# DLRM tower: the top MLP spread over a shifted software-pipeline round, with one pairs buffer per block

A Trainium2 kernel in raw Bass, reviewed for correctness before it was run.

## The reference

~~~python
import numpy as np
import jax
import jax.numpy as jnp
def _softmax(x, axis=-1):
    return jax.nn.softmax(x, axis=axis)
def _gelu(x):
    return jax.nn.gelu(x, approximate=True)
def _silu(x):
    return jax.nn.silu(x)
def _sigmoid(x):
    return jax.nn.sigmoid(x)
def _layernorm(x, axis=-1, eps=1e-05):
    m = jnp.mean(x, axis=axis, keepdims=True)
    v = jnp.var(x, axis=axis, keepdims=True)
    return (x - m) / jnp.sqrt(v + eps)
def _scatter_add(tgt, idx, src, axis=0):
    return tgt.at[idx].add(src)
def _segment_sum(src, seg, n):
    return jax.ops.segment_sum(src, seg, n)
kernel_name = 'mk_dlrm_tower_d1_rec_r8_15f584'
def setup_inputs(seed: int=0):
    np.random.seed(seed)
    _w = jnp.asarray
    def _rec_inputs():
        import jax
        import jax.numpy as jnp
        _tk = jax.random.key(seed)
        dense_ctx = jax.random.normal(jax.random.fold_in(_tk, 190), (512, 16), jnp.float32)
        ids = jnp.stack([jax.random.randint(jax.random.fold_in(_tk, 200 + f), (512,), 0, v, jnp.int32) for f, v in enumerate([1000, 12500, 1250, 1250, 1250, 1000, 12500, 12500, 1000, 1000, 1250, 1250, 12500, 1000, 1250, 12500, 12500, 1000, 1250, 1000, 12500, 12500, 1000, 1250, 1250, 1000, 1250, 1000, 1000, 1000, 1000, 1250])], axis=1)
        tbl_0 = 0.05 * jax.random.normal(jax.random.fold_in(_tk, 500 + 0), (1000, 256), jnp.float32)
        tbl_1 = 0.05 * jax.random.normal(jax.random.fold_in(_tk, 500 + 1), (12500, 256), jnp.float32)
        tbl_2 = 0.05 * jax.random.normal(jax.random.fold_in(_tk, 500 + 2), (1250, 256), jnp.float32)
        tbl_3 = 0.05 * jax.random.normal(jax.random.fold_in(_tk, 500 + 3), (1250, 256), jnp.float32)
        tbl_4 = 0.05 * jax.random.normal(jax.random.fold_in(_tk, 500 + 4), (1250, 256), jnp.float32)
        tbl_5 = 0.05 * jax.random.normal(jax.random.fold_in(_tk, 500 + 5), (1000, 256), jnp.float32)
        tbl_6 = 0.05 * jax.random.normal(jax.random.fold_in(_tk, 500 + 6), (12500, 256), jnp.float32)
        tbl_7 = 0.05 * jax.random.normal(jax.random.fold_in(_tk, 500 + 7), (12500, 256), jnp.float32)
        tbl_8 = 0.05 * jax.random.normal(jax.random.fold_in(_tk, 500 + 8), (1000, 256), jnp.float32)
        tbl_9 = 0.05 * jax.random.normal(jax.random.fold_in(_tk, 500 + 9), (1000, 256), jnp.float32)
        tbl_10 = 0.05 * jax.random.normal(jax.random.fold_in(_tk, 500 + 10), (1250, 256), jnp.float32)
        tbl_11 = 0.05 * jax.random.normal(jax.random.fold_in(_tk, 500 + 11), (1250, 256), jnp.float32)
        tbl_12 = 0.05 * jax.random.normal(jax.random.fold_in(_tk, 500 + 12), (12500, 256), jnp.float32)
        tbl_13 = 0.05 * jax.random.normal(jax.random.fold_in(_tk, 500 + 13), (1000, 256), jnp.float32)
        tbl_14 = 0.05 * jax.random.normal(jax.random.fold_in(_tk, 500 + 14), (1250, 256), jnp.float32)
        tbl_15 = 0.05 * jax.random.normal(jax.random.fold_in(_tk, 500 + 15), (12500, 256), jnp.float32)
        tbl_16 = 0.05 * jax.random.normal(jax.random.fold_in(_tk, 500 + 16), (12500, 256), jnp.float32)
        tbl_17 = 0.05 * jax.random.normal(jax.random.fold_in(_tk, 500 + 17), (1000, 256), jnp.float32)
        tbl_18 = 0.05 * jax.random.normal(jax.random.fold_in(_tk, 500 + 18), (1250, 256), jnp.float32)
        tbl_19 = 0.05 * jax.random.normal(jax.random.fold_in(_tk, 500 + 19), (1000, 256), jnp.float32)
        tbl_20 = 0.05 * jax.random.normal(jax.random.fold_in(_tk, 500 + 20), (12500, 256), jnp.float32)
        tbl_21 = 0.05 * jax.random.normal(jax.random.fold_in(_tk, 500 + 21), (12500, 256), jnp.float32)
        tbl_22 = 0.05 * jax.random.normal(jax.random.fold_in(_tk, 500 + 22), (1000, 256), jnp.float32)
        tbl_23 = 0.05 * jax.random.normal(jax.random.fold_in(_tk, 500 + 23), (1250, 256), jnp.float32)
        tbl_24 = 0.05 * jax.random.normal(jax.random.fold_in(_tk, 500 + 24), (1250, 256), jnp.float32)
        tbl_25 = 0.05 * jax.random.normal(jax.random.fold_in(_tk, 500 + 25), (1000, 256), jnp.float32)
        tbl_26 = 0.05 * jax.random.normal(jax.random.fold_in(_tk, 500 + 26), (1250, 256), jnp.float32)
        tbl_27 = 0.05 * jax.random.normal(jax.random.fold_in(_tk, 500 + 27), (1000, 256), jnp.float32)
        tbl_28 = 0.05 * jax.random.normal(jax.random.fold_in(_tk, 500 + 28), (1000, 256), jnp.float32)
        tbl_29 = 0.05 * jax.random.normal(jax.random.fold_in(_tk, 500 + 29), (1000, 256), jnp.float32)
        tbl_30 = 0.05 * jax.random.normal(jax.random.fold_in(_tk, 500 + 30), (1000, 256), jnp.float32)
        tbl_31 = 0.05 * jax.random.normal(jax.random.fold_in(_tk, 500 + 31), (1250, 256), jnp.float32)
        _rk = jax.random.fold_in(_tk, 7)
        W_top1 = 0.0441942 * jax.random.normal(jax.random.fold_in(_tk, 801), (512, 512), jnp.float32)
        W_top2 = 0.0441942 * jax.random.normal(jax.random.fold_in(_tk, 802), (512, 256), jnp.float32)
        W_top3 = 0.0625 * jax.random.normal(jax.random.fold_in(_tk, 803), (256, 1), jnp.float32)
        b_top1 = jnp.zeros((512,), jnp.float32)
        b_top2 = jnp.zeros((256,), jnp.float32)
        return (dense_ctx, ids, tbl_0, tbl_1, tbl_2, tbl_3, tbl_4, tbl_5, tbl_6, tbl_7, tbl_8, tbl_9, tbl_10, tbl_11, tbl_12, tbl_13, tbl_14, tbl_15, tbl_16, tbl_17, tbl_18, tbl_19, tbl_20, tbl_21, tbl_22, tbl_23, tbl_24, tbl_25, tbl_26, tbl_27, tbl_28, tbl_29, tbl_30, tbl_31, W_top1, b_top1, W_top2, b_top2, W_top3)
    dense_ctx, ids, tbl_0, tbl_1, tbl_2, tbl_3, tbl_4, tbl_5, tbl_6, tbl_7, tbl_8, tbl_9, tbl_10, tbl_11, tbl_12, tbl_13, tbl_14, tbl_15, tbl_16, tbl_17, tbl_18, tbl_19, tbl_20, tbl_21, tbl_22, tbl_23, tbl_24, tbl_25, tbl_26, tbl_27, tbl_28, tbl_29, tbl_30, tbl_31, W_top1, b_top1, W_top2, b_top2, W_top3 = _rec_inputs()
    def _L0_rec_setup():
        import jax, jax.numpy as jnp
        import numpy as np
        B, N, D = (1024, 32, 256)
        key = jax.random.key(seed)
        x = jax.random.normal(key, (B, N, D), dtype=jnp.float32)
        return {'x': x}
    _L0_rec_all = _L0_rec_setup()
    _L0_rec_in = {k: v for k, v in _L0_rec_all.items() if k in ()}
    del _L0_rec_all
    return {'dense_ctx': dense_ctx, 'ids': ids, 'tbl_0': tbl_0, 'tbl_1': tbl_1, 'tbl_2': tbl_2, 'tbl_3': tbl_3, 'tbl_4': tbl_4, 'tbl_5': tbl_5, 'tbl_6': tbl_6, 'tbl_7': tbl_7, 'tbl_8': tbl_8, 'tbl_9': tbl_9, 'tbl_10': tbl_10, 'tbl_11': tbl_11, 'tbl_12': tbl_12, 'tbl_13': tbl_13, 'tbl_14': tbl_14, 'tbl_15': tbl_15, 'tbl_16': tbl_16, 'tbl_17': tbl_17, 'tbl_18': tbl_18, 'tbl_19': tbl_19, 'tbl_20': tbl_20, 'tbl_21': tbl_21, 'tbl_22': tbl_22, 'tbl_23': tbl_23, 'tbl_24': tbl_24, 'tbl_25': tbl_25, 'tbl_26': tbl_26, 'tbl_27': tbl_27, 'tbl_28': tbl_28, 'tbl_29': tbl_29, 'tbl_30': tbl_30, 'tbl_31': tbl_31, 'W_top1': W_top1, 'b_top1': b_top1, 'W_top2': W_top2, 'b_top2': b_top2, 'W_top3': W_top3}
def reference(dense_ctx, ids, tbl_0, tbl_1, tbl_2, tbl_3, tbl_4, tbl_5, tbl_6, tbl_7, tbl_8, tbl_9, tbl_10, tbl_11, tbl_12, tbl_13, tbl_14, tbl_15, tbl_16, tbl_17, tbl_18, tbl_19, tbl_20, tbl_21, tbl_22, tbl_23, tbl_24, tbl_25, tbl_26, tbl_27, tbl_28, tbl_29, tbl_30, tbl_31, W_top1, b_top1, W_top2, b_top2, W_top3):
    import jax
    import jax.numpy as jnp
    def _L0_rec_ref(x):
        import jax, jax.numpy as jnp
        import numpy as np
        B, N, D = (1024, 32, 256)
        b, n, d = x.shape
        iu, ju = jnp.triu_indices(n, k=1)
        dots = jnp.einsum('bnd,bmd->bnm', x, x)
        return dots[:, iu, ju]
    e = jnp.stack([tbl_0[ids[:, 0]], tbl_1[ids[:, 1]], tbl_2[ids[:, 2]], tbl_3[ids[:, 3]], tbl_4[ids[:, 4]], tbl_5[ids[:, 5]], tbl_6[ids[:, 6]], tbl_7[ids[:, 7]], tbl_8[ids[:, 8]], tbl_9[ids[:, 9]], tbl_10[ids[:, 10]], tbl_11[ids[:, 11]], tbl_12[ids[:, 12]], tbl_13[ids[:, 13]], tbl_14[ids[:, 14]], tbl_15[ids[:, 15]], tbl_16[ids[:, 16]], tbl_17[ids[:, 17]], tbl_18[ids[:, 18]], tbl_19[ids[:, 19]], tbl_20[ids[:, 20]], tbl_21[ids[:, 21]], tbl_22[ids[:, 22]], tbl_23[ids[:, 23]], tbl_24[ids[:, 24]], tbl_25[ids[:, 25]], tbl_26[ids[:, 26]], tbl_27[ids[:, 27]], tbl_28[ids[:, 28]], tbl_29[ids[:, 29]], tbl_30[ids[:, 30]], tbl_31[ids[:, 31]]], axis=1)
    z = _L0_rec_ref(e)
    z = z.reshape(z.shape[0], -1)
    h = jnp.concatenate([z, dense_ctx], axis=1)
    h = jnp.maximum(h @ W_top1 + b_top1, 0.0)
    h = jnp.maximum(h @ W_top2 + b_top2, 0.0)
    y = h @ W_top3
    return y
_drawn_inputs = setup_inputs
def setup_inputs(seed=0):
    import zlib
    import numpy as np
    out = dict(_drawn_inputs(seed))
    spreads = {'b_top1': (0.0, 0.1), 'b_top2': (0.0, 0.1)}
    factors = {}
    for name, (base, spread) in spreads.items():
        noise = np.random.default_rng([zlib.crc32(name.encode()), seed]).standard_normal(out[name].shape)
        drawn = base * np.exp(spread * noise) if base else spread * noise
        out[name] = jnp.asarray(drawn.astype(out[name].dtype))
    for name, factor in factors.items():
        out[name] = (out[name] * factor).astype(out[name].dtype)
    return out
~~~

## The kernel before

This version passed the check below.

~~~python
from contextlib import ExitStack
import numpy as np
import concourse.bass as bass
from concourse import mybir
F32 = mybir.dt.float32
F32R = mybir.dt.float32r
I32 = mybir.dt.int32
ALU = mybir.AluOpType
ACT = mybir.ActivationFunctionType
P = 128
Q = 32
QUADS = P // Q
N_FIELDS = 32
LOOKED_UP = 4
GROUP = P // N_FIELDS
BATCH = 8
HALF = BATCH // 2
SAMPLES = BATCH * GROUP
BLOCK = 128
BATCHES = BLOCK // SAMPLES
UNIT = 2
PER_GATHER = P // SAMPLES
GATHERS = (N_FIELDS - LOOKED_UP) // PER_GATHER
FILLS = (GATHERS + 1) // 2
SLOTS = BATCHES * GATHERS
JJ = N_FIELDS // QUADS
ACT_SAMPLES = 1
FILL_BANKS = [f % 3 for f in range(15)] + [1]
RING = 4
def build_tower(nc, table, ids, small_tables, small_ids, chunk_rows, dense, w1, w1d, b1, w2, b2, w3, out):
    D = table.shape[1]
    DC = D // P
    B = out.shape[1]
    NB = B // BLOCK
    NM = NB * BATCHES
    H1, H2 = w1.shape[2], w2.shape[2]
    N1, N2 = H1 // P, H2 // P
    KR, CHUNKS = chunk_rows.shape
    assert N_FIELDS == Q and GROUP == QUADS and DC == 2 and CHUNKS % 2 == 0
    assert FILLS == BATCH // 2 == LOOKED_UP and BATCHES == 2 * UNIT and len(FILL_BANKS) == BATCHES * FILLS
    with ExitStack() as ctx:
        def sb(name, shape, dt=F32):
            return ctx.enter_context(nc.sbuf_tensor(name, shape, dt))
        def bank(name):
            return ctx.enter_context(nc.psum_tensor(name, [P, 512], F32))
        def sem(name):
            return ctx.enter_context(nc.semaphore(name))
        ids_sb = sb("ids_sb", [P, 2, NM * GATHERS], I32)
        row_ids = sb("row_ids", [P, NM * GATHERS], I32)
        ident = sb("ident", [P, P])
        small_ids_sb = sb("small_ids_sb", [KR, LOOKED_UP, B], I32)
        chunk_rows_sb = sb("chunk_rows_sb", [KR, CHUNKS])
        small_sb = sb("small_sb", [KR, 2, CHUNKS, D])
        high = sb("high", [KR, RING, D], F32R)
        low = sb("low", [KR, RING, D], F32R)
        one_hot = sb("one_hot", [KR, RING, B], F32R)
        kept = sb("kept", [P, DC, B, LOOKED_UP])
        rows = sb("rows", [P, SLOTS, D])
        xt = sb("xt", [P, BATCHES, DC, 2, SAMPLES, N_FIELDS], F32R)
        squares = sb("squares", [P, 2, UNIT * BATCH, N_FIELDS])
        pairs = sb("pairs", [P, JJ, BLOCK])
        dense_sb = sb("dense_sb", [dense.shape[0], B])
        w1d_sb = sb("w1d_sb", [dense.shape[0], H1])
        w1_sb = sb("w1_sb", [P, JJ, H1])
        w2_sb = sb("w2_sb", [P, N1, H2])
        w3_sb = sb("w3_sb", [P, N2])
        b1_sb = sb("b1_sb", [P, N1])
        b2_sb = sb("b2_sb", [P, N2])
        h1 = sb("h1", [P, N1, BLOCK])
        h2 = sb("h2", [P, N2, BLOCK])
        y = sb("y", [1, B])
        xt_ps = [bank(f"xt_ps{n}") for n in range(3)]
        dots_ps = [ctx.enter_context(nc.psum_tensor(f"dots_ps{n}", [P, HALF, 2, P], F32)) for n in range(2)]
        found_ps = [[dots_ps[n][:, c * 2:(c + 1) * 2, :, :].rearrange("p g h s -> p (g h s)") for c in range(DC)]
                    for n in range(2)]
        mlp_ps = bank("mlp_ps")
        loop_ps = [mlp_ps[:, n * BLOCK:(n + 1) * BLOCK] for n in range(N1)]
        last_l1_ps = [ps[:, 0:BLOCK] for ps in (*xt_ps, mlp_ps)]
        last_l2_ps = [ps[:, 0:BLOCK] for ps in found_ps[0]]
        last_l3_ps = found_ps[1][0][0:1, 0:BLOCK]
        ids_in = sem("ids_in")
        small_in = [[sem(f"small_in{k}_{c}") for c in range(0, CHUNKS, 2)] for k in range(LOOKED_UP)]
        small_ids_in = [sem(f"small_ids_in{k}") for k in range(LOOKED_UP)]
        chunk_rows_in = sem("chunk_rows_in")
        weights_in = sem("weights_in")
        biases_in = sem("biases_in")
        ident_zeroed = sem("ident_zeroed")
        ident_set = sem("ident_set")
        ids_ready = sem("ids_ready")
        high_ready = sem("high_ready")
        low_ready = sem("low_ready")
        one_hot_ready = sem("one_hot_ready")
        chunk_used = sem("chunk_used")
        found_kept = sem("found_kept")
        gathered = [sem(f"gathered{n}") for n in range(SLOTS)]
        transposed = sem("transposed")
        a_ready = sem("a_ready")
        b_ready = sem("b_ready")
        kept_a_ready = sem("kept_a_ready")
        kept_b_ready = sem("kept_b_ready")
        dots_done = sem("dots_done")
        aa_taken = sem("aa_taken")
        dots_taken = sem("dots_taken")
        moved_act = sem("moved_act")
        moved_dve = sem("moved_dve")
        l1_done = sem("l1_done")
        h1_ready = sem("h1_ready")
        l2_done = sem("l2_done")
        h2_ready = sem("h2_ready")
        l3_done = sem("l3_done")
        y_ready = sem("y_ready")
        stored = sem("stored")
        def earlier(b, n, by):
            return (b, n - by) if n >= by else (b - 1, n - by + BATCHES)
        def xt_fill(n, part, u):
            fields = min(2, GATHERS - 2 * u) * PER_GATHER
            at = 2 * PER_GATHER * u
            return xt[:, n, :, part, :, at:at + fields].rearrange("d c s f -> d c f s"), fields
        def fill_ps(n, u, fields):
            ps = xt_ps[FILL_BANKS[n * FILLS + u]][:]
            return ps.rearrange("d (c f s) -> d c f s", c=DC, s=SAMPLES)[:, :, 0:fields, :]
        def square(n, h, s, product):
            at = (n % UNIT) * BATCH + h * HALF
            return (squares[Q * s:Q * (s + 1), n // UNIT, at:at + HALF, :],
                    dots_ps[h][Q * s:Q * (s + 1), :, product, Q * s:Q * (s + 1)])
        def moves(unit, of):
            todo = []
            for s in (range(ACT_SAMPLES), range(ACT_SAMPLES, GROUP))[of]:
                for q in range(QUADS):
                    col = s * Q + unit * UNIT * BATCH
                    todo.append((pairs[Q * q:Q * (q + 1), :, col:col + UNIT * BATCH],
                                 squares[Q * s:Q * (s + 1), unit, :, JJ * q:JJ * (q + 1)].rearrange("i g j -> i j g")))
            return todo
        block = ctx.enter_context(nc.Block())
        @block.sync
        def _(sp):
            sp.dma_start(ids_sb[:], ids).then_inc(ids_in, 16)
            for k in range(LOOKED_UP):
                if k:
                    sp.dma_start(small_ids_sb[:, k, :],
                                 small_ids[:, k, :].to_broadcast([KR, B])).then_inc(small_ids_in[k], 16)
                if k >= 2:
                    sp.wait_ge(high_ready, (k - 1) * CHUNKS // 2)
                    sp.wait_ge(low_ready, (k - 1) * CHUNKS // 2)
                for c in range(0, CHUNKS, 2):
                    sp.dma_start(small_sb[:, k % 2, c:c + 2, :],
                                 small_tables[k][:, c:c + 2, :]).then_inc(small_in[k][c // 2], 16)
            for to, source in ((b1_sb, b1), (b2_sb, b2), (w3_sb, w3)):
                sp.dma_start(to[:], source).then_inc(biases_in, 16)
            for j in range(JJ):
                sp.dma_start(w1_sb[:, j, :], w1[:, j, :]).then_inc(weights_in, 16)
            sp.dma_start(w1d_sb[:], w1d).then_inc(weights_in, 16)
            sp.dma_start(w2_sb[:], w2).then_inc(weights_in, 16)
            sp.dma_start(dense_sb[:], dense).then_inc(weights_in, 16)
            sp.wait_ge(y_ready, NB)
            sp.dma_start(out, y[:]).then_inc(stored, 16)
            sp.wait_ge(stored, 16)
        @block.gpsimd
        def _(pool):
            nc.gpsimd.memset(ident[:], 0.0).then_inc(ident_zeroed, 1)
            pool.wait_ge(ident_zeroed, 1)
            nc.gpsimd.affine_select(out=ident[:], in_=ident[:], compare_op=ALU.not_equal, fill=1.0, base=0,
                                    pattern=[[-1, P]], channel_multiplier=1).then_inc(ident_set, 1)
            pool.wait_ge(ids_ready, 1)
            for m in range(NM):
                for t in range(GATHERS):
                    slot = m % BATCHES * GATHERS + t
                    if m >= BATCHES and t % 2 == 0:
                        pool.wait_ge(transposed, (m - BATCHES) * FILLS + t // 2 + 1)
                    nc.gpsimd.indirect_dma_start(
                        rows[:, slot, :], None, table,
                        bass.IndirectOffsetOnAxis(ap=row_ids[:, m * GATHERS + t:m * GATHERS + t + 1], axis=0)).then_inc(gathered[slot], 16)
        @block.vector
        def _(dve):
            dve.wait_ge(ids_in, 16)
            nc.vector.tensor_tensor(row_ids[:], ids_sb[:, 0, :], ids_sb[:, 1, :], ALU.add).then_inc(ids_ready, 1)
            def take_b(b, n, u):
                dve.wait_ge(a_ready, b * BATCHES * FILLS + (n * FILLS + u + 1))
                to, fields = xt_fill(n, 1, u)
                nc.vector.tensor_tensor(to, fill_ps(n, u, fields), xt_fill(n, 0, u)[0],
                                        ALU.subtract).then_inc(b_ready, 1)
            def take_kept_b(b, n):
                dve.wait_ge(kept_a_ready, b * BATCHES + (n + 1))
                nc.vector.tensor_tensor(xt[:, n, :, 1, :, N_FIELDS - LOOKED_UP:],
                                        kept[:, :, bass.ds((b * BATCHES + n) * SAMPLES, SAMPLES), :],
                                        xt[:, n, :, 0, :, N_FIELDS - LOOKED_UP:],
                                        ALU.subtract).then_inc(kept_b_ready, 1)
            def take_dots(b, n, h):
                dve.wait_ge(aa_taken, b * BATCHES * 2 + (2 * n + h + 1))
                for s in range(GROUP):
                    to, ab = square(n, h, s, 1)
                    last = nc.vector.tensor_tensor(to, ab, to, ALU.add)
                last.then_inc(dots_taken, 1)
            def move(unit, u):
                todo = moves(unit, 1)
                for to, source in todo[(u - 1) * len(todo) // 3:u * len(todo) // 3]:
                    last = nc.vector.tensor_copy(to, source)
                if u == 3:
                    last.then_inc(moved_dve, 1)
            def step(b, n, first):
                for u in range(FILLS):
                    take_b(b, n, u)
                    if u == 0 and not (first and n < 2):
                        take_dots(*earlier(b, n, 2), 1)
                    if u == 2:
                        take_dots(*earlier(b, n, 1), 0)
                    if u == 3:
                        take_kept_b(b, n)
                    if u == 1 and (n == 3 or n == 1 and not first):
                        dve.wait_ge(dots_taken, b * BATCHES * 2 + 2 * (n - 1))
                    if u == 1 and n == 3 and not first:
                        dve.wait_ge(l1_done, N1 * b)
                    if u and n == 3:
                        move(0, u)
                    if u and n == 1 and not first:
                        move(1, u)
            dve.wait_ge(chunk_rows_in, 16)
            for i in range(LOOKED_UP * CHUNKS):
                k, c = divmod(i, CHUNKS)
                if c == 0:
                    dve.wait_ge(small_ids_in[k], 16)
                if i >= RING:
                    dve.wait_ge(chunk_used, i - RING + 1)
                nc.vector.tensor_scalar(one_hot[:, i % RING, :], small_ids_sb[:, k, :], chunk_rows_sb[:, c:c + 1],
                                        None, ALU.is_equal).then_inc(one_hot_ready, 1)
                if i % 2 == 1:
                    dve.wait_ge(high_ready, (i + 1) // 2)
                    at = (i - 1) % RING
                    nc.vector.tensor_tensor(low[:, at:at + 2, :], small_sb[:, k % 2, c - 1:c + 1, :],
                                            high[:, at:at + 2, :], ALU.subtract).then_inc(low_ready, 1)
                if c == CHUNKS - 1 and k:
                    take_b(0, 0, k - 1)
            take_b(0, 0, FILLS - 1)
            take_kept_b(0, 0)
            for n in range(1, BATCHES):
                step(0, n, True)
            with dve.Fori(1, NB) as b:
                for n in range(BATCHES):
                    step(b, n, False)
            take_dots(NB - 1, BATCHES - 2, 1)
            take_dots(NB - 1, BATCHES - 1, 0)
            take_dots(NB - 1, BATCHES - 1, 1)
            dve.wait_ge(dots_taken, NB * BATCHES * 2)
            for u in range(1, 4):
                move(1, u)
        @block.scalar
        def _(act):
            act.dma_start(small_ids_sb[:, 0, :], small_ids[:, 0, :].to_broadcast([KR, B])).then_inc(small_ids_in[0], 16)
            act.dma_start(chunk_rows_sb[:], chunk_rows).then_inc(chunk_rows_in, 16)
            def keep_found(k):
                act.wait_ge(chunk_used, (k + 1) * CHUNKS)
                for c in range(DC):
                    last = nc.scalar.copy(kept[:, c, :, k], found_ps[k % 2][c])
                last.then_inc(found_kept, 1)
            def take_a(b, n, u):
                act.wait_ge(transposed, b * BATCHES * FILLS + (n * FILLS + u + 1))
                to, fields = xt_fill(n, 0, u)
                nc.scalar.copy(to, fill_ps(n, u, fields)).then_inc(a_ready, 1)
            def take_aa(b, n, h, first):
                act.wait_ge(dots_done, b * BATCHES * 2 + (2 * n + h + 1))
                if h == 0 and n % UNIT == 0 and not first:
                    act.wait_ge(moved_dve, 2 * b + (n // UNIT - 1))
                for s in range(GROUP):
                    to, aa = square(n, h, s, 0)
                    last = nc.scalar.mul(to, aa, 0.5)
                last.then_inc(aa_taken, 1)
            def take_kept_a(b, n):
                nc.scalar.copy(xt[:, n, :, 0, :, N_FIELDS - LOOKED_UP:],
                               kept[:, :, bass.ds((b * BATCHES + n) * SAMPLES, SAMPLES), :]
                               ).then_inc(kept_a_ready, 1)
            def move(unit, part):
                todo = moves(unit, 0)
                for to, source in todo[part * len(todo) // 2:(part + 1) * len(todo) // 2]:
                    last = nc.scalar.copy(to, source)
                if part:
                    last.then_inc(moved_act, 1)
            def relu1(b, banks, n):
                nc.scalar.activation(h1[:, n, :], banks[n], ACT.Relu, bias=b1_sb[:, n:n + 1]).then_inc(h1_ready, 1)
            def relu2(banks, n):
                nc.scalar.activation(h2[:, n, :], banks[n], ACT.Relu, bias=b2_sb[:, n:n + 1]).then_inc(h2_ready, 1)
            def keep_y(b, ps):
                act.wait_ge(l3_done, b + 1)
                nc.scalar.copy(y[:, bass.ds(b * BLOCK, BLOCK)], ps).then_inc(y_ready, 1)
            for k in range(LOOKED_UP):
                for c in range(0, CHUNKS, 2):
                    i = k * CHUNKS + c
                    if i >= RING:
                        act.wait_ge(chunk_used, i + 2 - RING)
                    act.wait_ge(small_in[k][c // 2], 16)
                    nc.scalar.copy(high[:, i % RING:i % RING + 2, :],
                                   small_sb[:, k % 2, c:c + 2, :]).then_inc(high_ready, 1)
                if k:
                    keep_found(k - 1)
                    take_a(0, 0, k - 1)
            keep_found(LOOKED_UP - 1)
            take_a(0, 0, FILLS - 1)
            act.wait_ge(found_kept, LOOKED_UP)
            take_kept_a(0, 0)
            act.wait_ge(biases_in, 48)
            def step(b, n, first):
                for u in range(FILLS):
                    take_a(b, n, u)
                    if u == 0 and not (first and n < 2):
                        take_aa(*earlier(b, n, 2), 1, first)
                    if u == 2:
                        take_aa(*earlier(b, n, 1), 0, first)
                    if u == 1:
                        take_kept_a(b, n)
                    if n == 3 and not first:
                        if u == 0:
                            act.wait_ge(l1_done, N1 * b)
                            for k in range(N1):
                                relu1(b - 1, loop_ps, k)
                        if u == 2:
                            act.wait_ge(l2_done, b)
                            for k in range(N2):
                                relu2(loop_ps, k)
                        if u == 3:
                            keep_y(b - 1, mlp_ps[0:1, 0:BLOCK])
                    if u == 2 and (n == 3 or n == 1 and not first):
                        act.wait_ge(dots_taken, b * BATCHES * 2 + 2 * (n - 1))
                    if u >= 2 and n == 3:
                        move(0, u - 2)
                    if u >= 2 and n == 1 and not first:
                        move(1, u - 2)
            for n in range(1, BATCHES):
                step(0, n, True)
            with act.Fori(1, NB) as b:
                for n in range(BATCHES):
                    step(b, n, False)
            take_aa(NB - 1, BATCHES - 2, 1, False)
            take_aa(NB - 1, BATCHES - 1, 0, False)
            take_aa(NB - 1, BATCHES - 1, 1, False)
            act.wait_ge(dots_taken, NB * BATCHES * 2)
            move(1, 0)
            move(1, 1)
            for k in range(N1):
                act.wait_ge(l1_done, (NB - 1) * N1 + k + 1)
                relu1(NB - 1, last_l1_ps, k)
            act.wait_ge(l2_done, NB)
            for k in range(N2):
                relu2(last_l2_ps, k)
            keep_y(NB - 1, last_l3_ps)
        @block.tensor
        def _(pe):
            def look_up(k):
                if k >= 2:
                    pe.wait_ge(found_kept, k - 1)
                for c in range(CHUNKS):
                    i = k * CHUNKS + c
                    pe.wait_ge(one_hot_ready, i + 1)
                    if c % 2 == 0:
                        pe.wait_ge(high_ready, i // 2 + 1)
                        pe.wait_ge(low_ready, i // 2 + 1)
                    for part in (high, low):
                        for d in range(DC):
                            last = nc.tensor.matmul(
                                found_ps[k % 2][d], part[:, i % RING, d * P:(d + 1) * P], one_hot[:, i % RING, :],
                                start=(c == 0 and part is high), stop=(c == CHUNKS - 1 and part is low))
                    last.then_inc(chunk_used, 1)
            def fill(b, n, u):
                at_fill = n * FILLS + u
                ps = xt_ps[FILL_BANKS[at_fill]]
                if not (isinstance(b, int) and b == 0 and at_fill < 3):
                    last_use = max(f - (f >= at_fill) * len(FILL_BANKS) for f in range(len(FILL_BANKS))
                                   if FILL_BANKS[f] == FILL_BANKS[at_fill])
                    pe.wait_ge(b_ready, b * BATCHES * FILLS + (last_use + 1))
                for t in range(2 * u, min(2 * u + 2, GATHERS)):
                    slot = n * GATHERS + t
                    pe.wait_ge(gathered[slot], 16 * (b + 1))
                    for c in range(DC):
                        at = (2 * c + t % 2) * P
                        last = nc.tensor.transpose(ps[:, at:at + P],
                                                   rows[:, slot, c * P:(c + 1) * P], ident[:])
                last.then_inc(transposed, 1)
            def dots(b, n, u, first):
                h = u // 2
                if u == 0:
                    pe.wait_ge(b_ready, b * BATCHES * FILLS + (n + 1) * FILLS)
                    pe.wait_ge(kept_b_ready, b * BATCHES + (n + 1))
                if u % 2 == 0 and not (first and n == 0):
                    pe.wait_ge(dots_taken, b * BATCHES * 2 + (2 * n + h - 1))
                for g in range(2 * u, 2 * u + 2):
                    for c in range(DC):
                        x = xt[:, n, c, :, g * GROUP:(g + 1) * GROUP, :].rearrange("d h s f -> d h (s f)")
                        last = nc.tensor.matmul(dots_ps[h][:, g % HALF, :, :], x[:, 0, :], x,
                                                start=(c == 0), stop=(c == DC - 1))
                if u % 2 == 1:
                    last.then_inc(dots_done, 1)
            def layer1_chunk(b, n, banks):
                for j in range(JJ):
                    nc.tensor.matmul(banks[n], w1_sb[:, j, n * P:(n + 1) * P], pairs[:, j, :],
                                     start=(j == 0), stop=False)
                nc.tensor.matmul(banks[n], w1d_sb[:, n * P:(n + 1) * P], dense_sb[:, bass.ds(b * BLOCK, BLOCK)],
                                 start=False, stop=True).then_inc(l1_done, 1)
            def layer2(n, k, banks):
                done = nc.tensor.matmul(banks[n], w2_sb[:, k, n * P:(n + 1) * P], h1[:, k, :],
                                        start=(k == 0), stop=(k == N1 - 1))
                if n == N2 - 1 and k == N1 - 1:
                    done.then_inc(l2_done, 1)
            def pairs_complete(b):
                pe.wait_ge(moved_dve, 2 * (b + 1))
                pe.wait_ge(moved_act, 2 * (b + 1))
            def layer3(b, ps):
                for k in range(N2):
                    pe.wait_ge(h2_ready, N2 * b + (k + 1))
                    last = nc.tensor.matmul(ps, w3_sb[:, k:k + 1], h2[:, k, :], start=(k == 0), stop=(k == N2 - 1))
                last.then_inc(l3_done, 1)
            def dots_behind(b, n, u, first):
                if u:
                    dots(*earlier(b, n, 1), u - 1, first)
                elif not (first and n == 1):
                    dots(*earlier(b, n, 2), FILLS - 1, first)
            pe.wait_ge(ident_set, 1)
            for u in range(FILLS):
                look_up(u)
                fill(0, 0, u)
            pe.wait_ge(found_kept, LOOKED_UP)
            for n in range(1, BATCHES):
                for u in range(FILLS):
                    fill(0, n, u)
                    dots_behind(0, n, u, True)
            pe.wait_ge(weights_in, 16 * (JJ + 3))
            pe.wait_ge(biases_in, 48)
            with pe.Fori(1, NB) as b:
                for n in range(BATCHES):
                    for u in range(FILLS):
                        fill(b, n, u)
                        dots_behind(b, n, u, False)
                        if n == 2:
                            if u == 0:
                                pairs_complete(b - 1)
                            layer1_chunk(b - 1, u, loop_ps)
                        if n == 3 and u == 1:
                            pe.wait_ge(h1_ready, N1 * b)
                            for i in range(N2):
                                for k in range(N1):
                                    layer2(i, k, loop_ps)
                        if n == 3 and u == 3:
                            pe.wait_ge(h2_ready, N2 * b)
                            layer3(b - 1, mlp_ps[0:1, 0:BLOCK])
            dots(NB - 1, BATCHES - 2, FILLS - 1, False)
            for u in range(FILLS):
                dots(NB - 1, BATCHES - 1, u, False)
            pe.wait_ge(y_ready, NB - 1)
            pairs_complete(NB - 1)
            for k in range(N1 + 1):
                if k < N1:
                    layer1_chunk(NB - 1, k, last_l1_ps)
                if k:
                    pe.wait_ge(h1_ready, (NB - 1) * N1 + k)
                    for n in range(N2):
                        layer2(n, k - 1, last_l2_ps)
            layer3(NB - 1, last_l3_ps)
def kernel(**inputs):
    import concourse.bacc as bacc
    from concourse.bass_utils import run_bass_kernel_spmd
    a = {k: np.asarray(v) for k, v in inputs.items()}
    ids, dense = a["ids"], a["dense_ctx"]
    B, F = ids.shape
    nb, nm = B // BLOCK, B // SAMPLES
    tables = [a[f"tbl_{f}"] for f in range(F)]
    by_size = sorted(range(F), key=lambda f: -tables[f].shape[0])
    order = sorted(by_size[:F - LOOKED_UP]) + sorted(by_size[F - LOOKED_UP:])
    gathered, looked_up = order[:F - LOOKED_UP], order[F - LOOKED_UP:]
    samples = np.arange(B).reshape(nb, GROUP, B // nb // GROUP).transpose(0, 2, 1).reshape(nm, SAMPLES)
    ids_m = ids[samples]
    per_gather = ids_m[:, :, gathered].reshape(nm, SAMPLES, GATHERS, PER_GATHER).transpose(3, 1, 0, 2)
    first_row = np.cumsum([0] + [tables[f].shape[0] for f in gathered[:-1]]).astype(np.int32)
    base = np.repeat(first_row.reshape(GATHERS, PER_GATHER).T, SAMPLES, axis=0)
    chunks = 8
    n_rows = tables[looked_up[0]].shape[0]
    kr = n_rows // chunks
    assert kr <= P and kr * chunks == n_rows and all(tables[f].shape[0] == n_rows for f in looked_up)
    W1 = a["W_top1"]
    H1 = W1.shape[1]
    row_of = np.zeros((F, F), np.int64)
    iu, ju = np.triu_indices(F, k=1)
    row_of[iu, ju] = row_of[ju, iu] = np.arange(len(iu))
    i, j = np.nonzero(1 - np.eye(F, dtype=np.int64))
    w1 = np.zeros((QUADS, Q, JJ, H1), W1.dtype)
    w1[j // JJ, i, j % JJ] = W1[row_of[np.array(order)[i], np.array(order)[j]]]
    arrays = {
        "table": np.concatenate([tables[f] for f in gathered], axis=0),
        "ids": np.stack([per_gather.reshape(P, -1), np.tile(base, (1, nm))], axis=1),
        "small_tables": np.stack([tables[f].reshape(kr, chunks, -1) for f in looked_up]),
        "small_ids": ids_m[:, :, looked_up].reshape(B, LOOKED_UP).T[None],
        "chunk_rows": np.arange(n_rows, dtype=np.float32).reshape(kr, chunks),
        "dense": dense.T,
        "w1": w1.reshape(P, JJ, H1),
        "w1d": W1[len(iu):],
        "b1": a["b_top1"].reshape(-1, P).T,
        "w2": a["W_top2"].reshape(H1 // P, P, -1).transpose(1, 0, 2),
        "b2": a["b_top2"].reshape(-1, P).T,
        "w3": a["W_top3"].reshape(-1, P).T,
    }
    arrays = {k: np.ascontiguousarray(v) for k, v in arrays.items()}
    nc = bacc.Bacc("TRN2", target_bir_lowering=False, num_devices=1)
    args = [nc.dram_tensor(k, v.shape, mybir.dt.from_np(v.dtype), kind="ExternalInput").ap() for k, v in arrays.items()]
    args.append(nc.dram_tensor("out", (1, B), F32, kind="ExternalOutput").ap())
    build_tower(nc, *args)
    got = run_bass_kernel_spmd(nc, [arrays], core_ids=[0]).results[0]["out"]
    return got.reshape(B, 1)
~~~

## The change

The version rotates the block loop by two batches, so that one trip covers batches 2 and 3 of block b and batches 0 and 1 of block b+1. The MLP of block b−1 is spread over the sixteen fill positions of that trip by the `ROUND` table, with layer 1 cut into half-chunks. `pairs` gets one slot per block, so the moves no longer wait for layer 1 of the previous block, and each move of a unit is spread over four fills. The second-to-last block's layer 1 and first relu ride in the last two steps through `LAST_ROUND`, and the rest of its MLP runs after the final dots.

~~~diff
--- before.py
+++ after.py
@@ -25,8 +25,10 @@
 SLOTS = BATCHES * GATHERS
 JJ = N_FIELDS // QUADS
 ACT_SAMPLES = 1
 FILL_BANKS = [f % 3 for f in range(15)] + [1]
+ROUND = {"layer1": [2, 3, 4, 6, 7, 8, 9, 10], "relu1": 11, "layer2": [13, 14], "relu2": 15, "layer3": 15}
+LAST_ROUND = {"layer1": [2, 2, 3, 3, 4, 4, 5, 5], "relu1": 6, "layer2": [], "relu2": None, "layer3": None}
 RING = 4
 def build_tower(nc, table, ids, small_tables, small_ids, chunk_rows, dense, w1, w1d, b1, w2, b2, w3, out):
     D = table.shape[1]
     DC = D // P
@@ -57,9 +59,9 @@
         kept = sb("kept", [P, DC, B, LOOKED_UP])
         rows = sb("rows", [P, SLOTS, D])
         xt = sb("xt", [P, BATCHES, DC, 2, SAMPLES, N_FIELDS], F32R)
         squares = sb("squares", [P, 2, UNIT * BATCH, N_FIELDS])
-        pairs = sb("pairs", [P, JJ, BLOCK])
+        pairs = sb("pairs", [P, NB, JJ, BLOCK])
         dense_sb = sb("dense_sb", [dense.shape[0], B])
         w1d_sb = sb("w1d_sb", [dense.shape[0], H1])
         w1_sb = sb("w1_sb", [P, JJ, H1])
         w2_sb = sb("w2_sb", [P, N1, H2])
@@ -111,8 +113,12 @@
         y_ready = sem("y_ready")
         stored = sem("stored")
         def earlier(b, n, by):
             return (b, n - by) if n >= by else (b - 1, n - by + BATCHES)
+        def before_first(b):
+            return isinstance(b, int) and b < 0
+        def is_first(b):
+            return isinstance(b, int) and b == 0
         def xt_fill(n, part, u):
             fields = min(2, GATHERS - 2 * u) * PER_GATHER
             at = 2 * PER_GATHER * u
             return xt[:, n, :, part, :, at:at + fields].rearrange("d c s f -> d c f s"), fields
@@ -122,16 +128,20 @@
         def square(n, h, s, product):
             at = (n % UNIT) * BATCH + h * HALF
             return (squares[Q * s:Q * (s + 1), n // UNIT, at:at + HALF, :],
                     dots_ps[h][Q * s:Q * (s + 1), :, product, Q * s:Q * (s + 1)])
-        def moves(unit, of):
+        def unit_to_move(b, n, u):
+            if u == 0:
+                b, n = earlier(b, n, 1)
+            return (b if n == 3 else b - 1, 1 - n // 2, (u - 1) % FILLS) if n % UNIT and not before_first(b if n == 3 else b - 1) else None
+        def moves(b, unit, of, part, parts):
             todo = []
             for s in (range(ACT_SAMPLES), range(ACT_SAMPLES, GROUP))[of]:
                 for q in range(QUADS):
                     col = s * Q + unit * UNIT * BATCH
-                    todo.append((pairs[Q * q:Q * (q + 1), :, col:col + UNIT * BATCH],
-                                 squares[Q * s:Q * (s + 1), unit, :, JJ * q:JJ * (q + 1)].rearrange("i g j -> i j g")))
-            return todo
+                    to = pairs[Q * q:Q * (q + 1), b, :, col:col + UNIT * BATCH]
+                    todo.append((to, squares[Q * s:Q * (s + 1), unit, :, JJ * q:JJ * (q + 1)].rearrange("i g j -> i j g")))
+            return todo[part * len(todo) // parts:(part + 1) * len(todo) // parts]
         block = ctx.enter_context(nc.Block())
         @block.sync
         def _(sp):
             sp.dma_start(ids_sb[:], ids).then_inc(ids_in, 16)
@@ -190,31 +200,26 @@
                 for s in range(GROUP):
                     to, ab = square(n, h, s, 1)
                     last = nc.vector.tensor_tensor(to, ab, to, ALU.add)
                 last.then_inc(dots_taken, 1)
-            def move(unit, u):
-                todo = moves(unit, 1)
-                for to, source in todo[(u - 1) * len(todo) // 3:u * len(todo) // 3]:
+            def move(b, unit, part):
+                if part == 0:
+                    dve.wait_ge(dots_taken, b * BATCHES * 2 + (unit + 1) * UNIT * 2)
+                for to, source in moves(b, unit, 1, part, FILLS):
                     last = nc.vector.tensor_copy(to, source)
-                if u == 3:
+                if part == FILLS - 1:
                     last.then_inc(moved_dve, 1)
-            def step(b, n, first):
+            def step(b, n):
                 for u in range(FILLS):
                     take_b(b, n, u)
-                    if u == 0 and not (first and n < 2):
+                    if u == 0 and not before_first(earlier(b, n, 2)[0]):
                         take_dots(*earlier(b, n, 2), 1)
                     if u == 2:
                         take_dots(*earlier(b, n, 1), 0)
                     if u == 3:
                         take_kept_b(b, n)
-                    if u == 1 and (n == 3 or n == 1 and not first):
-                        dve.wait_ge(dots_taken, b * BATCHES * 2 + 2 * (n - 1))
-                    if u == 1 and n == 3 and not first:
-                        dve.wait_ge(l1_done, N1 * b)
-                    if u and n == 3:
-                        move(0, u)
-                    if u and n == 1 and not first:
-                        move(1, u)
+                    if unit_to_move(b, n, u):
+                        move(*unit_to_move(b, n, u))
             dve.wait_ge(chunk_rows_in, 16)
             for i in range(LOOKED_UP * CHUNKS):
                 k, c = divmod(i, CHUNKS)
                 if c == 0:
@@ -231,19 +236,21 @@
                 if c == CHUNKS - 1 and k:
                     take_b(0, 0, k - 1)
             take_b(0, 0, FILLS - 1)
             take_kept_b(0, 0)
-            for n in range(1, BATCHES):
-                step(0, n, True)
-            with dve.Fori(1, NB) as b:
-                for n in range(BATCHES):
-                    step(b, n, False)
+            for n in range(1, BATCHES + 2):
+                step(n // BATCHES, n % BATCHES)
+            with dve.Fori(1, NB - 1) as b:
+                for n in range(2, BATCHES + 2):
+                    step(b + n // BATCHES, n % BATCHES)
+            step(NB - 1, 2)
+            step(NB - 1, 3)
+            move(NB - 1, 0, FILLS - 1)
             take_dots(NB - 1, BATCHES - 2, 1)
             take_dots(NB - 1, BATCHES - 1, 0)
             take_dots(NB - 1, BATCHES - 1, 1)
-            dve.wait_ge(dots_taken, NB * BATCHES * 2)
-            for u in range(1, 4):
-                move(1, u)
+            for part in range(FILLS):
+                move(NB - 1, 1, part)
         @block.scalar
         def _(act):
             act.dma_start(small_ids_sb[:, 0, :], small_ids[:, 0, :].to_broadcast([KR, B])).then_inc(small_ids_in[0], 16)
             act.dma_start(chunk_rows_sb[:], chunk_rows).then_inc(chunk_rows_in, 16)
@@ -255,11 +262,11 @@
             def take_a(b, n, u):
                 act.wait_ge(transposed, b * BATCHES * FILLS + (n * FILLS + u + 1))
                 to, fields = xt_fill(n, 0, u)
                 nc.scalar.copy(to, fill_ps(n, u, fields)).then_inc(a_ready, 1)
-            def take_aa(b, n, h, first):
+            def take_aa(b, n, h):
                 act.wait_ge(dots_done, b * BATCHES * 2 + (2 * n + h + 1))
-                if h == 0 and n % UNIT == 0 and not first:
+                if h == 0 and n % UNIT == 0 and not is_first(b):
                     act.wait_ge(moved_dve, 2 * b + (n // UNIT - 1))
                 for s in range(GROUP):
                     to, aa = square(n, h, s, 0)
                     last = nc.scalar.mul(to, aa, 0.5)
@@ -267,18 +274,21 @@
             def take_kept_a(b, n):
                 nc.scalar.copy(xt[:, n, :, 0, :, N_FIELDS - LOOKED_UP:],
                                kept[:, :, bass.ds((b * BATCHES + n) * SAMPLES, SAMPLES), :]
                                ).then_inc(kept_a_ready, 1)
-            def move(unit, part):
-                todo = moves(unit, 0)
-                for to, source in todo[part * len(todo) // 2:(part + 1) * len(todo) // 2]:
+            def move(b, unit, part):
+                if part == 1:
+                    act.wait_ge(dots_taken, b * BATCHES * 2 + (unit + 1) * UNIT * 2)
+                for to, source in moves(b, unit, 0, part - 1, FILLS - 1) if part else ():
                     last = nc.scalar.copy(to, source)
-                if part:
+                if part == FILLS - 1:
                     last.then_inc(moved_act, 1)
-            def relu1(b, banks, n):
+            def relu1(banks, n):
                 nc.scalar.activation(h1[:, n, :], banks[n], ACT.Relu, bias=b1_sb[:, n:n + 1]).then_inc(h1_ready, 1)
-            def relu2(banks, n):
-                nc.scalar.activation(h2[:, n, :], banks[n], ACT.Relu, bias=b2_sb[:, n:n + 1]).then_inc(h2_ready, 1)
+            def relu2(b, banks):
+                act.wait_ge(l2_done, b + 1)
+                for n in range(N2):
+                    nc.scalar.activation(h2[:, n, :], banks[n], ACT.Relu, bias=b2_sb[:, n:n + 1]).then_inc(h2_ready, 1)
             def keep_y(b, ps):
                 act.wait_ge(l3_done, b + 1)
                 nc.scalar.copy(y[:, bass.ds(b * BLOCK, BLOCK)], ps).then_inc(y_ready, 1)
             for k in range(LOOKED_UP):
@@ -296,51 +306,48 @@
             take_a(0, 0, FILLS - 1)
             act.wait_ge(found_kept, LOOKED_UP)
             take_kept_a(0, 0)
             act.wait_ge(biases_in, 48)
-            def step(b, n, first):
+            def mlp(b, at, schedule):
+                if at == schedule["relu1"]:
+                    act.wait_ge(l1_done, N1 * (b + 1))
+                    for k in range(N1):
+                        relu1(loop_ps, k)
+                if at == schedule["relu2"]:
+                    relu2(b, loop_ps)
+                    keep_y(b, loop_ps[0][0:1, :])
+            def step(b, n, mlp_block=None, at=0, schedule=None):
                 for u in range(FILLS):
                     take_a(b, n, u)
-                    if u == 0 and not (first and n < 2):
-                        take_aa(*earlier(b, n, 2), 1, first)
+                    if u == 0 and not before_first(earlier(b, n, 2)[0]):
+                        take_aa(*earlier(b, n, 2), 1)
                     if u == 2:
-                        take_aa(*earlier(b, n, 1), 0, first)
+                        take_aa(*earlier(b, n, 1), 0)
                     if u == 1:
                         take_kept_a(b, n)
-                    if n == 3 and not first:
-                        if u == 0:
-                            act.wait_ge(l1_done, N1 * b)
-                            for k in range(N1):
-                                relu1(b - 1, loop_ps, k)
-                        if u == 2:
-                            act.wait_ge(l2_done, b)
-                            for k in range(N2):
-                                relu2(loop_ps, k)
-                        if u == 3:
-                            keep_y(b - 1, mlp_ps[0:1, 0:BLOCK])
-                    if u == 2 and (n == 3 or n == 1 and not first):
-                        act.wait_ge(dots_taken, b * BATCHES * 2 + 2 * (n - 1))
-                    if u >= 2 and n == 3:
-                        move(0, u - 2)
-                    if u >= 2 and n == 1 and not first:
-                        move(1, u - 2)
-            for n in range(1, BATCHES):
-                step(0, n, True)
-            with act.Fori(1, NB) as b:
+                    if schedule:
+                        mlp(mlp_block, at + u, schedule)
+                    if unit_to_move(b, n, u):
+                        move(*unit_to_move(b, n, u))
+            for n in range(1, BATCHES + 2):
+                step(n // BATCHES, n % BATCHES)
+            with act.Fori(1, NB - 1) as b:
                 for n in range(BATCHES):
-                    step(b, n, False)
-            take_aa(NB - 1, BATCHES - 2, 1, False)
-            take_aa(NB - 1, BATCHES - 1, 0, False)
-            take_aa(NB - 1, BATCHES - 1, 1, False)
-            act.wait_ge(dots_taken, NB * BATCHES * 2)
-            move(1, 0)
-            move(1, 1)
+                    step(b + (n + 2) // BATCHES, (n + 2) % BATCHES, b - 1, n * FILLS, ROUND)
+            for n in range(2):
+                step(NB - 1, n + 2, NB - 2, n * FILLS, LAST_ROUND)
+            move(NB - 1, 0, FILLS - 1)
+            take_aa(NB - 1, BATCHES - 2, 1)
+            take_aa(NB - 1, BATCHES - 1, 0)
+            take_aa(NB - 1, BATCHES - 1, 1)
+            for part in range(FILLS):
+                move(NB - 1, 1, part)
+            relu2(NB - 2, loop_ps)
+            keep_y(NB - 2, loop_ps[0][0:1, :])
             for k in range(N1):
                 act.wait_ge(l1_done, (NB - 1) * N1 + k + 1)
-                relu1(NB - 1, last_l1_ps, k)
-            act.wait_ge(l2_done, NB)
-            for k in range(N2):
-                relu2(last_l2_ps, k)
+                relu1(last_l1_ps, k)
+            relu2(NB - 1, last_l2_ps)
             keep_y(NB - 1, last_l3_ps)
         @block.tensor
         def _(pe):
             def look_up(k):
@@ -360,9 +367,9 @@
                     last.then_inc(chunk_used, 1)
             def fill(b, n, u):
                 at_fill = n * FILLS + u
                 ps = xt_ps[FILL_BANKS[at_fill]]
-                if not (isinstance(b, int) and b == 0 and at_fill < 3):
+                if not (is_first(b) and at_fill < 3):
                     last_use = max(f - (f >= at_fill) * len(FILL_BANKS) for f in range(len(FILL_BANKS))
                                    if FILL_BANKS[f] == FILL_BANKS[at_fill])
                     pe.wait_ge(b_ready, b * BATCHES * FILLS + (last_use + 1))
                 for t in range(2 * u, min(2 * u + 2, GATHERS)):
@@ -372,28 +379,29 @@
                         at = (2 * c + t % 2) * P
                         last = nc.tensor.transpose(ps[:, at:at + P],
                                                    rows[:, slot, c * P:(c + 1) * P], ident[:])
                 last.then_inc(transposed, 1)
-            def dots(b, n, u, first):
+            def dots(b, n, u):
                 h = u // 2
                 if u == 0:
                     pe.wait_ge(b_ready, b * BATCHES * FILLS + (n + 1) * FILLS)
                     pe.wait_ge(kept_b_ready, b * BATCHES + (n + 1))
-                if u % 2 == 0 and not (first and n == 0):
+                if u % 2 == 0 and not (is_first(b) and n == 0):
                     pe.wait_ge(dots_taken, b * BATCHES * 2 + (2 * n + h - 1))
                 for g in range(2 * u, 2 * u + 2):
                     for c in range(DC):
                         x = xt[:, n, c, :, g * GROUP:(g + 1) * GROUP, :].rearrange("d h s f -> d h (s f)")
                         last = nc.tensor.matmul(dots_ps[h][:, g % HALF, :, :], x[:, 0, :], x,
                                                 start=(c == 0), stop=(c == DC - 1))
                 if u % 2 == 1:
                     last.then_inc(dots_done, 1)
-            def layer1_chunk(b, n, banks):
-                for j in range(JJ):
-                    nc.tensor.matmul(banks[n], w1_sb[:, j, n * P:(n + 1) * P], pairs[:, j, :],
+            def layer1(b, n, half, banks):
+                for j in range(half * JJ // 2, (half + 1) * JJ // 2):
+                    nc.tensor.matmul(banks[n], w1_sb[:, j, n * P:(n + 1) * P], pairs[:, b, j, :],
                                      start=(j == 0), stop=False)
-                nc.tensor.matmul(banks[n], w1d_sb[:, n * P:(n + 1) * P], dense_sb[:, bass.ds(b * BLOCK, BLOCK)],
-                                 start=False, stop=True).then_inc(l1_done, 1)
+                if half:
+                    nc.tensor.matmul(banks[n], w1d_sb[:, n * P:(n + 1) * P], dense_sb[:, bass.ds(b * BLOCK, BLOCK)],
+                                     start=False, stop=True).then_inc(l1_done, 1)
             def layer2(n, k, banks):
                 done = nc.tensor.matmul(banks[n], w2_sb[:, k, n * P:(n + 1) * P], h1[:, k, :],
                                         start=(k == 0), stop=(k == N1 - 1))
                 if n == N2 - 1 and k == N1 - 1:
@@ -405,49 +413,62 @@
                 for k in range(N2):
                     pe.wait_ge(h2_ready, N2 * b + (k + 1))
                     last = nc.tensor.matmul(ps, w3_sb[:, k:k + 1], h2[:, k, :], start=(k == 0), stop=(k == N2 - 1))
                 last.then_inc(l3_done, 1)
-            def dots_behind(b, n, u, first):
-                if u:
-                    dots(*earlier(b, n, 1), u - 1, first)
-                elif not (first and n == 1):
-                    dots(*earlier(b, n, 2), FILLS - 1, first)
+            def mlp(b, at, schedule):
+                for i, when in enumerate(schedule["layer1"]):
+                    if at == when:
+                        if i == 0:
+                            pairs_complete(b)
+                            pe.wait_ge(a_ready, ((b + 1) * BATCHES + 2) * FILLS + 1)
+                        layer1(b, i // 2, i % 2, loop_ps)
+                for i, when in enumerate(schedule["layer2"]):
+                    if at == when:
+                        if i == 0:
+                            pe.wait_ge(h1_ready, N1 * (b + 1))
+                        for k in range(N1):
+                            layer2(i, k, loop_ps)
+                if at == schedule["layer3"]:
+                    pe.wait_ge(h2_ready, N2 * (b + 1))
+                    layer3(b, loop_ps[0][0:1, :])
+            def step(b, n, mlp_block=None, at=0, schedule=None):
+                for u in range(FILLS):
+                    fill(b, n, u)
+                    if u:
+                        dots(*earlier(b, n, 1), u - 1)
+                    elif not before_first(earlier(b, n, 2)[0]):
+                        dots(*earlier(b, n, 2), FILLS - 1)
+                    if schedule:
+                        mlp(mlp_block, at + u, schedule)
             pe.wait_ge(ident_set, 1)
             for u in range(FILLS):
                 look_up(u)
                 fill(0, 0, u)
             pe.wait_ge(found_kept, LOOKED_UP)
-            for n in range(1, BATCHES):
-                for u in range(FILLS):
-                    fill(0, n, u)
-                    dots_behind(0, n, u, True)
+            for n in range(1, BATCHES + 2):
+                step(n // BATCHES, n % BATCHES)
             pe.wait_ge(weights_in, 16 * (JJ + 3))
-            pe.wait_ge(biases_in, 48)
-            with pe.Fori(1, NB) as b:
+            with pe.Fori(1, NB - 1) as b:
                 for n in range(BATCHES):
-                    for u in range(FILLS):
-                        fill(b, n, u)
-                        dots_behind(b, n, u, False)
-                        if n == 2:
-                            if u == 0:
-                                pairs_complete(b - 1)
-                            layer1_chunk(b - 1, u, loop_ps)
-                        if n == 3 and u == 1:
-                            pe.wait_ge(h1_ready, N1 * b)
-                            for i in range(N2):
-                                for k in range(N1):
-                                    layer2(i, k, loop_ps)
-                        if n == 3 and u == 3:
-                            pe.wait_ge(h2_ready, N2 * b)
-                            layer3(b - 1, mlp_ps[0:1, 0:BLOCK])
-            dots(NB - 1, BATCHES - 2, FILLS - 1, False)
+                    step(b + (n + 2) // BATCHES, (n + 2) % BATCHES, b - 1, n * FILLS, ROUND)
+            for n in range(2):
+                step(NB - 1, n + 2, NB - 2, n * FILLS, LAST_ROUND)
+            dots(NB - 1, BATCHES - 2, FILLS - 1)
             for u in range(FILLS):
-                dots(NB - 1, BATCHES - 1, u, False)
-            pe.wait_ge(y_ready, NB - 1)
+                dots(NB - 1, BATCHES - 1, u)
+            pe.wait_ge(h1_ready, N1 * (NB - 1))
+            for n in range(N2):
+                for k in range(N1):
+                    layer2(n, k, loop_ps)
+            pe.wait_ge(h2_ready, N2 * (NB - 1))
+            layer3(NB - 2, loop_ps[0][0:1, :])
             pairs_complete(NB - 1)
             for k in range(N1 + 1):
                 if k < N1:
-                    layer1_chunk(NB - 1, k, last_l1_ps)
+                    if last_l1_ps[k] is last_l1_ps[-1]:
+                        pe.wait_ge(y_ready, NB - 1)
+                    for half in range(2):
+                        layer1(NB - 1, k, half, last_l1_ps)
                 if k:
                     pe.wait_ge(h1_ready, (NB - 1) * N1 + k)
                     for n in range(N2):
                         layer2(n, k - 1, last_l2_ps)
~~~

## The check

The check is the build for the chip, then a run in the instruction-level simulator with its race detector on. The run must end, and the outputs must be finite and agree with the reference within bounds. The ways it can end:

A. it passes
B. a data race: two accesses to the same memory (SBUF, PSUM or DRAM) that nothing orders, a PSUM bank conflict among them
C. a semaphore race: a wait that different increments can meet, or an increment or clear that is not ordered with a wait and can change what the wait sees
D. deadlock or hang: instructions wait on each other for ever, whether the build finds the cycle, the simulator stops, or the run times out
E. NaN or inf turns up in an output or on the way
F. wrong values: finite, but they differ from the reference by more than the check allows
G. a read of memory that was never written or still holds another tile's data, or an access out of bounds
H. the build refuses the kernel: no space, an operand or instruction that the hardware rules do not allow, or a check of the builder such as low-precision accumulation
I. the chip stops the program with an error

## The review, before the run

Constants: NB=4, BATCHES=4, FILLS=4, N1=4, N2=2, JJ=8.

**Trip coverage.** The prologue runs (0,1) to (1,1). `Fori(1, NB - 1)` makes two trips, (1,2) to (2,1) and (2,2) to (3,1), and the tail runs (3,2) and (3,3). Every engine sees the old order of fills, takes and dots. `before_first` and `is_first` are true only for Python ints, and the loop never touches a block below 1 in the places that `is_first` guards, nor one below 0 in those that `before_first` guards.

**Moves.** `unit_to_move` gives unit 0 of block b at (b,3) u=1..3 and (b+1,0) u=0. Unit 1 of block b−1 comes at (b,1) u=1..3 and (b,2) u=0.
- The wait is 8b+4 or 8b+8 on `dots_taken`. The last needed take is at u=0 of the step where the move starts.
- DVE moves 12 copies as 3+3+3+3. ACT moves 4 as 1+1+2, skipping part 0. Each unit increments once, on part 3.
- After the tail steps, part 3 of (3,0) and all four parts of (3,1) are issued explicitly. The totals are 8 on `moved_dve` and 8 on `moved_act`.

**`squares` reuse.** `take_aa` of (b,0,0) waits `moved_dve` ≥ 2b−1, which is unit 0 of block b−1. For (b,2,0) it waits 2b, which is unit 1 of block b−1. ACT's own reads precede its rewrite in program order, as before, and the `dots_done` that the rewrite waits for follows, through `b_ready` and `a_ready`, a `take_a` issued after those reads.

**`pairs`.** Each slot is written once, so removing the `l1_done` wait from DVE is sound. `pairs_complete(b)` wants 2(b+1) on both counters. The last increments come at (b+1,2) u=0, and PE waits at u=2 of that step. They depend on `dots_done` from PE's own u=0, so there is no cycle.

**`mlp_ps`, one bank shared by all MLP stages.**
- Half-chunks run in the order i//2, i%2, so each 128-column group closes before the next `start` clears the bank's written-bits (the Trainium skill, "PSUM — Partial Sum Buffer"). Other work between the halves is in other banks.
- relu1 waits for all four `l1_done`, layer 2 for all `h1_ready`, relu2 for `l2_done`, layer 3 for all `h2_ready`, and `keep_y` for `l3_done`.
- The next layer 1 waits `a_ready` ≥ `((b + 1) * BATCHES + 2) * FILLS + 1`: 25, 41 and 57. That is `take_a` of (b+1,2,0), the first `take_a` after ACT's `keep_y(b - 1)` at position 15. ACT runs in order, so the read precedes the overwrite. PE issued that fill two positions earlier, so the wait can be met.
- The last block uses `mlp_ps` only for k=3, behind `y_ready` ≥ 3.

**h1 and h2.** relu1 of block m follows layer 1 of m, which follows layer 2 of m−1 on PE. relu2 of m follows layer 2 of m, which follows layer 3 of m−1. Both also hold through the tail.

**Tail deadlock.** `LAST_ROUND` finishes layer 1 of block 2 at (3,3) u=1, and ACT's relu1 is at u=2. PE then finishes the dots before waiting on `h1_ready` ≥ 12. ACT reaches `relu2(NB - 2)` after its moves, which need `dots_taken` 32 from dots already issued. `l3_done` 3 lets `keep_y` go, then the last block follows.

**Removed `biases_in` wait on PE.** `w3_sb` is read only after `h2_ready`. ACT raises that after its own `act.wait_ge(biases_in, 48)`, so the order holds transitively. `fill` already relies on such an order for ACT's reads.

**Final banks.** The xt banks are free because dots of (3,3) waits for all 64 `b_ready`. The found banks are free after `pairs_complete(3)`.

**Space.** `pairs` grows from 4 to 16 KiB, and the total is about 203,650 bytes per partition. That is below the roughly 208 KiB left on trn2 (the Trainium skill, "SBUF — State Buffer"). PSUM stays at eight banks.

**Numerics.** Accumulation order and dtypes are unchanged. All 32×4 partitions, 8 j and 128 columns of each slot are written.

**Least trusted.** The bare register index in `pairs[Q * q:Q * (q + 1), b, :, col:col + UNIT * BATCH]` is new: earlier dynamic accesses used `bass.ds`. It also makes writes through register addresses run beside PE reads of another slot. The slots are disjoint at run time, and the index stays within 0..3.

Chances: A 84%, B 5%, C 1%, D 2%, E 0.5%, F 1.5%, G 1%, H 4.5%, I 0.5%.
Forecast: A

## The result

The version passed the check.

## Why

No earlier try and no run with a part left out is shown. The pass says the whole holds; which line carries which part is read from the code. The broken variants below are not run.

**`pairs`, the `l1_done` wait removed from DVE.** Call a position n*4+u within a round, counted from step (m+1,2) for MLP block m. `ROUND` puts layer 1 of block m at positions 2 to 10. Over the same stretch, DVE moves unit 0 of block m+1: u=1..3 of (m+1,3) and u=0 of (m+2,0), which are positions 5 to 8. With the old single-block buffer and no wait, those copies could overwrite columns that layer 1 still reads. `pairs = sb("pairs", [P, NB, JJ, BLOCK])` gives each block its own slot, so only the read-after-write remains, and `pairs_complete(b)` orders that.

**`mlp_ps` between blocks.** Layer 1 of block m must not start while ACT reads block m−1's y there. On ACT, `keep_y` for block m−1 stands at position 15, u=3 of (m+1,1). PE waits `a_ready` ≥ 25, 41 and 57, each reached by the `take_a` at u=0 of (m+1,2), one position later. `pairs_complete` gives the same order by itself. Its `moved_act` ≥ 2(m+1) is met by part 3 of unit 1, also at u=0 of (m+1,2) on ACT, after `keep_y`. By this reading, dropping the `a_ready` line alone would not open a race.

**`mlp_ps` within a block.** Four layer 1 outputs share one bank. `layer1(b, i // 2, i % 2, loop_ps)` runs both halves of one output before the next output's `start`. Had the order been all first halves and then all second halves, each later `start` would have cleared the bank's written-bits. On a chip, the earlier outputs' second halves would then have overwritten their partial sums: finite, wrong numbers.

**`squares`.** Unit 0 of block b−1 finishes moving at u=0 of (b,0). ACT rewrites that half at u=2 of (b,1), behind `moved_dve` ≥ 2b−1. Unit 1 finishes at u=0 of (b,2) and is rewritten at u=2 of (b,3), behind 2b. ACT's own copies come earlier in its stream than a `take_a` whose `a_ready` leads, through DVE's `b_ready` and PE's dots, to the `dots_done` that the rewrite waits for.

**Counts.** Each unit's last part increments `moved_dve` and `moved_act` once, eight times in all. DVE's 12 copies split 3+3+3+3 and ACT's four split 1+1+2, so no copy is lost. The tail supplies what the steps leave out: `move(NB - 1, 0, FILLS - 1)` and four parts of unit 1. Without that part 3, both counters would end at 7, and `pairs_complete(NB - 1)` would wait for 8 for ever.

**Position 15 and the tail.** At position 15 PE issues its fill and dots first, then waits `h2_ready`. ACT has passed `take_a`, meets `l2_done` from position 14, runs relu2, and only then waits `l3_done`. PE answers with layer 3. In the tail, `pe.wait_ge(y_ready, NB - 1)` guards k=3 in `mlp_ps`. The earlier `h1_ready` waits of that loop are met by relu1 calls that follow `keep_y(NB - 2)` on ACT, so this order too is held twice.

**`biases_in` on PE.** `w3_sb` is read after `h2_ready`, which ACT raises only after its own wait for 48.

The evidence does not settle which of the doubled waits the race detector used, nor whether the new schedule is faster.

## On a chip

The run shows nothing about the time gained from the new schedule, nor about a chip run of it. The moves now write `pairs` at an address that depends on the loop register; the Trainium skill, "SBUF — State Buffer", says the compiler back end does not check the alignment of a start held in a register, though a block's stride here is 4096 bytes by the code. That a block lands in the intended slot on the chip rests on the code and the simulated run.

## The review in hindsight

The forecast of A was right. The deciding steps were counting the trips as (1,2) to (2,1) and (2,2) to (3,1), placing each `move` part in a step, and closing `mlp_ps` reuse with the thresholds 25, 41 and 57. Its least-trusted place, the bare register index in `pairs`, built and simulated without complaint.

The `mlp_ps` argument is sound but leaves something out. It rests reuse on `a_ready` in the rounds and on `y_ready` in the tail, and does not notice that `pairs_complete` and the tail's `h1_ready` waits already order the same accesses through ACT's program order. The conclusion stands, but a reader could take those two lines for the only guards.

The `pairs` paragraph is also thin. "Each slot is written once" is correct, yet it does not show the overlap of positions 2 to 10 with 5 to 8 that calls for separate slots once the wait is gone.

## What to carry to other kernels

When a loop is rotated or a stage is spread over more of it, number the positions of one round and write each buffer's readers and writers against them; an overlap shows where a removed wait must be replaced, here by a separate slot. Positions on different engines are not ordered by themselves, so the lack of an overlap proves nothing without a wait. Count increments through prologue, loop and tail together, since parts that fall past the last step must be issued by hand. Where several accumulation outputs share a PSUM bank and a 32-partition quadrant, check that each one finishes before the next `start`. For each wait, also look for a second path through in-order engines, so that it is clear which lines the order really depends on; such a path is not by itself a reason to drop a wait.
